# A change to a kernel

A Trainium2 kernel in Tile. Each change is traced through the code before it is run; then its result is given, and at the end why.

## The inputs

From the reference program:

~~~python
kernel_name = 'mk_sandwich_d1_jaxref_r2_320b6b'
_drawn_inputs = setup_inputs
def setup_inputs(seed: int=0):
    np.random.seed(seed)
    _w = jnp.asarray
    def _L0_attn_setup():
        import jax, jax.numpy as jnp
        import numpy as np
        D_MODEL = 512
        NUM_HEADS = 16
        HEAD_DIM = D_MODEL // NUM_HEADS
        ALPHA = 1.0
        key = jax.random.key(seed)
        ks = jax.random.split(key, 9)
        B, T, D = (2, 1024, D_MODEL)
        s = 1.0 / np.sqrt(D)
        inp = {'x': jax.random.normal(ks[0], (B, T, D), dtype=jnp.float32), 'Wq': jax.random.uniform(ks[1], (D, D), jnp.float32, -s, s), 'bq': jax.random.uniform(ks[2], (D,), jnp.float32, -s, s), 'Wk': jax.random.uniform(ks[3], (D, D), jnp.float32, -s, s), 'bk': jax.random.uniform(ks[4], (D,), jnp.float32, -s, s), 'Wv': jax.random.uniform(ks[5], (D, D), jnp.float32, -s, s), 'bv': jax.random.uniform(ks[6], (D,), jnp.float32, -s, s), 'Wo': jax.random.uniform(ks[7], (D, D), jnp.float32, -s, s), 'bo': jax.random.uniform(ks[8], (D,), jnp.float32, -s, s)}
        return inp
    _L0_attn_in = _L0_attn_setup()
    def _L0_ffn_setup():
        import jax, jax.numpy as jnp
        import numpy as np
        IN_FEATURES = 512
        ACT_BITS = 4
        def _hadamard(size: int) -> np.ndarray:
            h = np.array([[1.0]], dtype=np.float64)
            while h.shape[0] < size:
                h = np.block([[h, h], [h, -h]])
            return (h / np.sqrt(size)).astype(np.float32)
        def _quantize_activations(x, bits=ACT_BITS):
            pos = 2 ** (bits - 1) - 1
            neg = 2 ** (bits - 1)
            scale = jnp.clip(jnp.max(jnp.abs(jax.lax.stop_gradient(x)), axis=-1, keepdims=True), 1e-05) / pos
            q = jnp.clip(jnp.round(x / scale), -neg, pos) * scale
            return x + jax.lax.stop_gradient(q - x)
        def _ternary_quantize_ste(w):
            scale = jnp.clip(jnp.mean(jnp.abs(jax.lax.stop_gradient(w)), axis=1, keepdims=True), 1e-05)
            n = w / scale
            tern = jnp.where(n > 0.5, 1.0, jnp.where(n < -0.5, -1.0, 0.0))
            q = tern * scale
            return w + jax.lax.stop_gradient(q - w)
        key = jax.random.key(seed)
        k1, k2 = jax.random.split(key)
        x = jax.random.normal(k1, (8, 4096, IN_FEATURES), dtype=jnp.float32)
        bound = 1.0 / np.sqrt(IN_FEATURES)
        weight = jax.random.uniform(k2, (512, IN_FEATURES), dtype=jnp.float32, minval=-bound, maxval=bound)
        return {'x': x, 'weight': weight}
    _L0_ffn_in = _L0_ffn_setup()
    _d = {'L0_attn_x': _L0_attn_in['x'], 'L0_attn_Wq': _L0_attn_in['Wq'], 'L0_attn_bq': _L0_attn_in['bq'], 'L0_attn_Wk': _L0_attn_in['Wk'], 'L0_attn_bk': _L0_attn_in['bk'], 'L0_attn_Wv': _L0_attn_in['Wv'], 'L0_attn_bv': _L0_attn_in['bv'], 'L0_attn_Wo': _L0_attn_in['Wo'], 'L0_attn_bo': _L0_attn_in['bo'], 'L0_ffn_weight': _L0_ffn_in['weight']}
    _x0 = _d['L0_attn_x']
    _d['L0_attn_x'] = jax.random.normal(jax.random.fold_in(jax.random.key(seed), 1), (8, 1024, 512), dtype=_x0.dtype)
    del _x0
    return _d
def setup_inputs(seed=0):
    import zlib
    import numpy as np
    out = dict(_drawn_inputs(seed))
    spreads = {}
    factors = {}
    for name, (base, spread) in spreads.items():
        noise = np.random.default_rng([zlib.crc32(name.encode()), seed]).standard_normal(out[name].shape)
        drawn = base * np.exp(spread * noise) if base else spread * noise
        out[name] = jnp.asarray(drawn.astype(out[name].dtype))
    for name, factor in factors.items():
        out[name] = (out[name] * factor).astype(out[name].dtype)
    return out
~~~

## The kernel

This version passes the check below.

~~~python
import math
from contextlib import ExitStack
import concourse.bass as bass
import concourse.tile as tile
from concourse import mybir
from concourse.masks import make_identity
from concourse._compat import with_exitstack
F32 = mybir.dt.float32
BF16 = mybir.dt.bfloat16
I32 = mybir.dt.int32
AF = mybir.ActivationFunctionType
ALU = mybir.AluOpType
AX = mybir.AxisListType
P = 128
B, T, D = 8, 1024, 512
H, HD = 16, 32
KD = D // P
CT = 512
NCHUNK = T // CT
TPC = CT // P
HPG = P // HD
NG = H // HPG
EPS = 1e-5
SCALE_MIN = 1e-5
QPOS = 7.0
MASKED = -3.0e38
ROUND = 12582912.0
ROOT_HD = math.sqrt(HD)
SLACK = 1.01
BAND_LIMIT = 12.5
NORM, REST = 3, 12
@with_exitstack
def sandwich_kernel(
    ctx: ExitStack,
    tc: tile.TileContext,
    x: bass.AP,
    wqT: bass.AP,
    bq: bass.AP,
    wkT: bass.AP,
    bk: bass.AP,
    wvT: bass.AP,
    bv: bass.AP,
    woT: bass.AP,
    bo: bass.AP,
    wf: bass.AP,
    had: bass.AP,
    out: bass.AP,
):
    nc = tc.nc
    PSUM = bass.MemoryType.PSUM
    xf = x.rearrange("b t d -> (b t) d")
    of = out.rearrange("b t d -> (b t) d")
    const = ctx.enter_context(tc.tile_pool(name="const", bufs=1))
    ident = const.tile([P, P], F32, name="ident")
    make_identity(nc, ident)
    ident_bf = const.tile([P, P], BF16, name="ident_bf")
    nc.vector.tensor_copy(ident_bf, ident)
    neghalf = const.tile([P, TPC], F32, name="neghalf")
    nc.gpsimd.memset(neghalf, -0.5)
    round_col = const.tile([P, 1], F32, name="round_col")
    nc.gpsimd.memset(round_col, ROUND)
    half1 = const.tile([P, 1], F32, name="half1")
    nc.gpsimd.memset(half1, 0.5)
    ones = const.tile([P, P], F32, name="ones")
    nc.gpsimd.memset(ones, 1.0)
    decay_cols = const.tile([P, 2, 2], F32, name="decay_cols")
    for own in range(2):
        for h in range(2):
            nc.gpsimd.iota(
                decay_cols[:, own, h : h + 1],
                pattern=[[0, 1]],
                base=-(P // 4 + h * P // 2 + (0 if own else P)),
                channel_multiplier=1,
                allow_small_or_imprecise_dtypes=True,
            )
    nc.gpsimd.memset(decay_cols[P // 2 :, 1, 0:1], MASKED)
    head_rows = const.tile([P, HD], BF16, name="head_rows")
    nc.gpsimd.memset(head_rows, 0.0)
    for hh in range(HPG):
        nc.gpsimd.memset(head_rows[hh * HD : (hh + 1) * HD, hh * 8 : (hh + 1) * 8], 1.0)
    bq_sb = const.tile([P, KD], F32, name="bq_sb")
    bk_sb = const.tile([P, KD], F32, name="bk_sb")
    bvT_sb = const.tile([P, KD], F32, name="bvT_sb")
    had_sb = const.tile([P, P], F32, name="had_sb")
    had0_sb = const.tile([P, P], F32, name="had0_sb")
    bqk_step = const.tile([P, 2, 2], F32, name="bqk_step")
    bo2 = const.tile([P, D], F32, name="bo2")
    allmax = const.tile([P, 1], F32, name="allmax")
    nc.gpsimd.memset(allmax, 0.0)
    ternT = const.tile([P, KD, D], BF16, name="ternT")
    wscale_row = const.tile([P, D], F32, name="wscale_row")
    def rstd_of(small, var, n, name):
        r = small.tile([P, n], F32, tag=f"rstd{n}", name=name)
        nc.gpsimd.tensor_scalar(r, var, EPS, None, ALU.add)
        nc.gpsimd.tensor_tensor(r, r, neghalf[:, :n], ALU.pow)
        return r
    def stats(small, src, name):
        st = small.tile([P, 6], F32, tag="st", name=f"st_{name}")
        mv = small.tile([P, 2], F32, tag="mv", name=f"mv_{name}")
        nc.vector.bn_stats(st, src)
        nc.vector.bn_aggr(mv, st)
        return mv
    def norm_in(pools, row0, xnT, t, name):
        xc = pools.row.tile([P, D], F32, tag="xc", name=f"xc_{name}", bufs=2)
        nc.sync.dma_start(xc, xf[row0, :])
        yield
        mv = stats(pools.small, xc, f"n_{name}")
        r = rstd_of(pools.small, mv[:, 1:2], 1, f"rstd_n_{name}")
        xn = pools.row.tile([P, D], F32, tag="xn", name=f"xn_{name}", bufs=1)
        nmr = pools.small.tile([P, 1], F32, tag="nmr", name=f"nmr_{name}")
        nc.gpsimd.tensor_scalar(nmr, mv[:, 0:1], r, -1.0, ALU.mult, ALU.mult)
        nc.scalar.activation(xn, xc, AF.Identity, bias=nmr, scale=r)
        yield
        pt = pools.ps_m.tile([P, KD, P], F32, tag="pm", name=f"xnT_ps_{name}")
        for k in range(KD):
            nc.tensor.transpose(pt[:, k, :], xn[:, k * P : (k + 1) * P], ident)
        nc.scalar.copy(xnT[:, :, t * P : (t + 1) * P], pt)
        yield
    def project(pools, name, lhs, rhs):
        ps = pools.ps_m.tile([P, D], F32, tag="pm", name=f"{name}_ps")
        for k in range(KD):
            nc.tensor.matmul(ps, lhs(k), rhs(k), start=(k == 0), stop=(k == KD - 1))
        return ps
    def project_qk(pools, which, w, bias_sb, dst, xnT, o, n):
        osl = slice(o * P, (o + 1) * P)
        ps = project(pools, f"{which}_{n}_{o}", lambda k: w[:, k, osl], lambda k: xnT[:, k, :])
        nc.scalar.activation(dst[:, o, :], ps, AF.Identity, bias=bias_sb[:, o : o + 1])
    def project_v(pools, w, v, xnT, t, n):
        tsl = slice(t * P, (t + 1) * P)
        ps = project(pools, f"v_{n}_{t}", lambda k: xnT[:, k, tsl], lambda k: w[:, k, :])
        nc.scalar.copy(v[:, t, :], ps)
    def rest(pools, n, row0, oT):
        row, small = pools.row, pools.small
        xr = row.tile([P, D], F32, tag="xr", name=f"xr_{n}", bufs=2)
        nc.sync.dma_start(xr, xf[row0, :])
        yield
        ps = project(pools, f"o_{n}", oT, lambda k: wo_sb[:, k, :])
        yield
        y = row.tile([P, D], F32, tag="y", name=f"y_{n}", bufs=1)
        nc.vector.tensor_tensor(y, ps, bo2, ALU.add)
        mva = stats(small, y, f"a_{n}")
        ra = rstd_of(small, mva[:, 1:2], 1, f"rstd_a_{n}")
        ca = small.tile([P, 1], F32, tag="ca", name=f"ca_{n}")
        nc.gpsimd.tensor_scalar(ca, mva[:, 0:1], ra, -1.0, ALU.mult, ALU.mult)
        yield
        x1 = row.tile([P, D], F32, tag="x1", name=f"x1_{n}", bufs=3)
        nc.vector.scalar_tensor_tensor(x1, y, ra, xr, ALU.mult, ALU.add)
        half = D // 2
        u = row.tile([P, D], F32, tag="u", name=f"u_{n}", bufs=1)
        nc.vector.tensor_tensor(u[:, :half], x1[:, :half], x1[:, half:], ALU.add)
        nc.vector.tensor_tensor(u[:, half:], x1[:, :half], x1[:, half:], ALU.subtract)
        u4 = u.rearrange("p (a b c) -> p a b c", a=2, b=2)
        w = row.tile([P, 2, 2, P], F32, tag="w", name=f"w_{n}", bufs=1)
        nc.vector.tensor_tensor(w[:, :, 0, :], u4[:, :, 0, :], u4[:, :, 1, :], ALU.add)
        nc.vector.tensor_tensor(w[:, :, 1, :], u4[:, :, 0, :], u4[:, :, 1, :], ALU.subtract)
        yield
        pt = pools.ps_m.tile([P, KD, P], F32, tag="pm", name=f"wT_ps_{n}")
        for k in range(KD):
            nc.tensor.transpose(pt[:, k, :], w[:, k // 2, k % 2, :], ident)
        wT = row.tile([P, KD, P], F32, tag="wT", name=f"wT_{n}", bufs=1)
        nc.scalar.copy(wT, pt)
        yield
        xh = pools.ps_m.tile([P, D], F32, tag="pm", name=f"h_{n}_ps")
        for k in range(KD):
            nc.tensor.matmul(
                xh[:, k * P : (k + 1) * P],
                wT[:, k, :],
                had_sb if k else had0_sb,
                start=True,
                stop=True,
            )
        sq = row.tile([P, D], BF16, tag="xh2", name=f"xh2_{n}", bufs=1)
        var = small.tile([P, 1], F32, tag="var", name=f"var_{n}")
        nc.scalar.activation(sq, xh, AF.Square, accum_out=var)
        rb = small.tile([P, 1], F32, tag="rstd1", name=f"rstd_b_{n}")
        nc.gpsimd.tensor_scalar(rb, var, 1.0 / D, EPS, ALU.mult, ALU.add)
        nc.gpsimd.tensor_tensor(rb, rb, neghalf[:, :1], ALU.pow)
        yield
        sc = small.tile([P, 1], F32, tag="sc", name=f"sc_{n}")
        nc.vector.tensor_reduce(sc, xh, AX.X, ALU.max, apply_absolute_value=True)
        nc.vector.tensor_scalar(sc, sc, rb, SCALE_MIN, ALU.mult, ALU.max)
        isc = small.tile([P, 1], F32, tag="isc", name=f"isc_{n}")
        nc.vector.reciprocal(isc, sc)
        nc.vector.tensor_scalar(isc, isc, rb, QPOS, ALU.mult, ALU.mult)
        yield
        qf = row.tile([P, D], F32, tag="qf", name=f"qf_{n}", bufs=1)
        nc.scalar.activation(qf, xh, AF.Identity, bias=round_col, scale=isc)
        qi = row.tile([P, D], BF16, tag="qi", name=f"qi_{n}", bufs=1)
        nc.vector.tensor_scalar(qi, qf, ROUND, QPOS, ALU.subtract, ALU.min)
        yield
        pq = pools.ps_m.tile([P, KD, P], BF16, tag="pm", name=f"qiT_ps_{n}")
        for k in range(KD):
            nc.tensor.transpose(pq[:, k, :], qi[:, k * P : (k + 1) * P], ident_bf)
        qiT = row.tile([P, KD, P], BF16, tag="qiT", name=f"qiT_{n}", bufs=1)
        nc.scalar.copy(qiT, pq)
        yield
        acc = project(pools, f"f_{n}", lambda k: qiT[:, k, :], lambda k: ternT[:, k, :])
        yield
        y2 = row.tile([P, D], F32, tag="y2", name=f"y2_{n}", bufs=1)
        nc.vector.scalar_tensor_tensor(y2, acc, sc, wscale_row, ALU.mult, ALU.mult)
        mvc = stats(small, y2, f"c_{n}")
        rc = rstd_of(small, mvc[:, 1:2], 1, f"rstd_c_{n}")
        cc = small.tile([P, 1], F32, tag="cc", name=f"cc_{n}")
        nc.gpsimd.tensor_scalar(cc, mvc[:, 0:1], rc, -1.0, ALU.mult, ALU.mult)
        nc.gpsimd.tensor_tensor(cc, cc, ca, ALU.add)
        yield
        nc.scalar.activation(y2, y2, AF.Identity, bias=cc, scale=rc)
        nc.gpsimd.tensor_tensor(y2, y2, x1, ALU.add)
        nc.sync.dma_start(of[row0, :], y2)
        yield
    class Pools:
        pass
    def band():
        es = ExitStack()
        pools = Pools()
        pools.row = es.enter_context(tc.tile_pool(name="row", bufs=2))
        pools.small = es.enter_context(tc.tile_pool(name="small", bufs=4))
        big = es.enter_context(tc.tile_pool(name="big", bufs=2))
        wts = es.enter_context(tc.tile_pool(name="wts", bufs=1))
        pools.ps_m = es.enter_context(tc.tile_pool(name="ps_m", bufs=3, space=PSUM))
        ps_s = es.enter_context(tc.tile_pool(name="ps_s", bufs=1, space=PSUM))
        ps_a = es.enter_context(tc.tile_pool(name="ps_a", bufs=1, space=PSUM))
        small, row = pools.small, pools.row
        class Chunk:
            def __init__(self, at):
                self.at = at
                self.b, self.c = divmod(at, NCHUNK)
                self.n = f"{self.b}_{self.c}"
                self.rests = []
        def norm_tile(ch, t):
            if t == 0:
                ch.xnT = big.tile([P, KD, CT], F32, tag="xnT", name=f"xnT_{ch.n}")
            r0 = ch.b * T + ch.c * CT + t * P
            return norm_in(pools, slice(r0, r0 + P), ch.xnT, t, f"{ch.n}_{t}")
        def norms(ch, which, srcs):
            ps = pools.ps_m.tile([P, CT], F32, tag="pm", name=f"n{which}_{ch.n}")
            for g, sq in enumerate(srcs):
                nc.tensor.matmul(
                    ps[g * HD : (g + 1) * HD, :], head_rows, sq, start=True, stop=True
                )
            m = small.tile([P, 1], F32, tag=f"m{which}", name=f"m{which}_{ch.n}")
            nc.vector.tensor_reduce(m, ps, AX.X, ALU.max)
            return m
        def squares(ch, which, src):
            sq = row.tile([P, KD, CT], BF16, tag="sq", name=f"sq{which}_{ch.n}", bufs=1)
            for o in range(0, KD, 2):
                nc.scalar.activation(sq[:, o : o + 2, :], src[:, o : o + 2, :], AF.Square)
            return [sq[:, o, :] for o in range(KD)]
        HB = 2
        HW = HB * P
        class Weight:
            def __init__(self, w, name):
                self.w, self.name = w, name
                self.a11, self.a12 = w[:, :HB, :HW], w[:, HB:, :HW]
                self.a21, self.a22 = w[:, :HB, HW:], w[:, HB:, HW:]
            def combine(self, engine):
                made = []
                for i in (1, 2, 4):
                    made.append(wts.tile([P, HB, HW], F32, name=f"{self.name}_s{i}"))
                s1, s2, s4 = made
                engine.tensor_tensor(s1, self.a21, self.a22, ALU.add)
                engine.tensor_tensor(s2, s1, self.a11, ALU.subtract)
                engine.tensor_tensor(s4, self.a12, s2, ALU.subtract)
                engine.tensor_tensor(self.a21, self.a11, self.a21, ALU.subtract)
                engine.tensor_scalar(self.a22, self.a22, -1.0, None, ALU.mult)
                self.parts = {
                    1: self.a11, 2: self.a12, 3: s4, 4: self.a22, 5: s1, 6: s2, 7: self.a21,
                }
        class Projections:
            ORDER = (1, 2, 6, 7, 5, 4, 3)
            def __init__(self, ch, before):
                self.ch, self.before, self.done = ch, before, 0
                ch.qT = big.tile([P, KD, CT], F32, tag="qT", name=f"qT_{ch.n}")
                ch.kT = big.tile([P, KD, CT], F32, tag="kT", name=f"kT_{ch.n}")
                ch.v = big.tile([P, TPC, D], F32, tag="v", name=f"v_{ch.n}")
            def combine(self, which):
                x = self.ch.xnT
                b11, b12 = x[:, :HB, :HW], x[:, :HB, HW:]
                b21, b22 = x[:, HB:, :HW], x[:, HB:, HW:]
                if which == 0:
                    t = big.tile([P, KD, HB, HW], F32, tag="T", name=f"T_{self.ch.n}", bufs=1)
                    self.t = t
                    nc.gpsimd.tensor_tensor(t[:, 0], b12, b11, ALU.subtract)
                    nc.gpsimd.tensor_tensor(t[:, 1], b22, t[:, 0], ALU.subtract)
                    self.parts = {1: b11, 2: b21, 3: b22, 5: t[:, 0], 6: t[:, 1]}
                else:
                    t = self.t
                    nc.gpsimd.tensor_tensor(t[:, 2], b22, b12, ALU.subtract)
                    nc.gpsimd.tensor_tensor(t[:, 3], t[:, 1], b21, ALU.subtract)
                    self.parts.update({7: t[:, 2], 4: t[:, 3]})
            def product(self):
                ch = self.ch
                kind, at = divmod(self.done, len(self.ORDER))
                self.done += 1
                which = self.ORDER[at]
                name = f"{'qkv'[kind]}{which}_{ch.n}"
                w, x = weights[kind].parts[which], self.parts[which]
                ps = pools.ps_m.tile([P, HB, HW], F32, tag="pm", name=f"{name}_ps")
                for o in range(HB):
                    osl = slice(o * P, (o + 1) * P)
                    for i in range(HB):
                        a, b = (x, w) if kind == 2 else (w, x)
                        nc.tensor.matmul(
                            ps[:, o, :], a[:, i, osl], b[:, i, :], start=(i == 0), stop=(i == HB - 1)
                        )
                dst = (ch.qT, ch.kT, ch.v)[kind]
                lo, hi = slice(0, HB), slice(HB, KD)
                left, right = slice(0, HW), slice(HW, 2 * HW)
                c11, c22 = dst[:, lo, left], dst[:, hi, right]
                c12, c21 = dst[:, lo, right], dst[:, hi, left]
                if kind == 2:
                    c12, c21 = c21, c12
                if which == 1:
                    self.u = row.tile([P, HB, HW], F32, tag="u2", name=f"u2_{name}", bufs=2)
                    if kind == 2:
                        nc.scalar.copy(self.u, ps)
                    else:
                        for o in range(HB):
                            nc.scalar.activation(
                                self.u[:, o, :],
                                ps[:, o, :],
                                AF.Identity,
                                bias=(bq_sb, bk_sb)[kind][:, o : o + 1],
                            )
                elif which == 2:
                    nc.vector.tensor_tensor(c11, ps, self.u, ALU.add)
                elif which == 6:
                    nc.vector.tensor_tensor(self.u, ps, self.u, ALU.add)
                elif which == 7:
                    self.u3 = row.tile([P, HB, HW], F32, tag="u3", name=f"u3_{name}", bufs=1)
                    if kind == 2:
                        nc.vector.tensor_tensor(self.u3, ps, self.u, ALU.add)
                    else:
                        for o in range(HB):
                            nc.vector.scalar_tensor_tensor(
                                self.u3[:, o, :],
                                ps[:, o, :],
                                bqk_step[:, kind, o : o + 1],
                                self.u[:, o, :],
                                ALU.add,
                                ALU.add,
                            )
                elif which == 5:
                    nc.vector.tensor_tensor(c22, ps, self.u3, ALU.add)
                    nc.vector.tensor_tensor(self.u, ps, self.u, ALU.add)
                elif which == 4:
                    nc.vector.tensor_tensor(c21, ps, self.u3, ALU.add)
                else:
                    nc.vector.tensor_tensor(c12, ps, self.u, ALU.add)
            def square(self):
                ch = self.ch
                self.sq = squares(ch, "k", ch.kT) if self.done >= 14 else squares(ch, "q", ch.qT)
            def bound(self):
                ch, before = self.ch, self.before
                if self.done < 14:
                    ch.mq = norms(ch, "q", self.sq)
                    return
                ch.mk = norms(ch, "k", self.sq)
                self.multiply()
            def multiply(self):
                ch, before = self.ch, self.before
                if ch.c:
                    mk = small.tile([P, 1], F32, tag="mkb", name=f"mkb_{ch.n}")
                    nc.vector.tensor_tensor(mk, ch.mk, before.mk, ALU.max)
                    mb = small.tile([P, 1], F32, tag="mb", name=f"mb_{ch.n}")
                    nc.vector.tensor_tensor(mb, ch.mq, before.mq, ALU.max)
                    nc.vector.tensor_tensor(mb, mb, mk, ALU.mult)
                    nc.vector.tensor_tensor(allmax, allmax, mb, ALU.max)
                else:
                    mk = ch.mk
                m2 = small.tile([P, 1], F32, tag="m2", name=f"m2_{ch.n}")
                nc.vector.tensor_tensor(m2, ch.mq, mk, ALU.mult)
                self.diag = diagonal(m2, ch.n)
            def shift(self):
                ch = self.ch
                shift = small.tile([P, 1], F32, tag="shift", name=f"shift_{ch.n}")
                nc.gpsimd.tensor_tensor(shift, spread_max(self.diag, ch.n), half1, ALU.pow)
                nc.gpsimd.tensor_scalar(shift, shift, -SLACK, -0.5, ALU.mult, ALU.add)
                nc.gpsimd.tensor_scalar(shift, shift, ROUND, None, ALU.add)
                nc.gpsimd.tensor_scalar(shift, shift, ROUND, None, ALU.subtract)
                ch.bias = small.tile([P, 2, 2], F32, tag="bias", name=f"bias_{ch.n}")
                nc.gpsimd.tensor_scalar(ch.bias, decay_cols, shift, None, ALU.add)
        def diagonal(col, n):
            diag = row.tile([P, P], F32, tag="diag", name=f"diag_{n}", bufs=1)
            nc.vector.tensor_scalar(diag, ident, col, None, ALU.mult)
            return diag
        def spread_max(diag, n):
            ps = pools.ps_m.tile([P, P], F32, tag="pm", name=f"m_ps_{n}")
            nc.tensor.matmul(ps, ones, diag, start=True, stop=True)
            m = small.tile([P, 1], F32, tag="spread", name=f"spread_{n}")
            nc.vector.tensor_reduce(m, ps, AX.X, ALU.max)
            return m
        class Unit:
            def __init__(self, ch, before, u):
                self.ch, self.before = ch, before
                self.half, self.g = divmod(u, NG)
                self.oT = ch.oT[self.half]
                self.n = f"{ch.n}_{self.half}_{self.g}"
                self.first = ch.c == 0 and self.half == 0
            def keys(self, which):
                m = 2 * self.half + which
                return (self.before, TPC - 1) if m < 0 else (self.ch, m)
            PARTS = ((0, 0, 2 * P, P), (-1, 0, P, 0), (1, P, P, 3 * P))
            def parts(self):
                return [p for p in self.PARTS if not (self.first and p[0] < 0)]
            def scores(self):
                ch, g = self.ch, self.g
                q0 = 2 * self.half * P
                s = ps_s.tile([P, HPG, 4 * P], F32, tag="s", name=f"s_{self.n}")
                for which, qc, w, sc in self.parts():
                    kc, at = self.keys(which)
                    for hh in range(HPG):
                        hsl = slice(hh * HD, (hh + 1) * HD)
                        nc.tensor.matmul(
                            s[:, hh, sc : sc + w],
                            kc.kT[hsl, g, at * P : (at + 1) * P],
                            ch.qT[hsl, g, q0 + qc : q0 + qc + w],
                            start=True,
                            stop=True,
                        )
                pr = big.tile([P, HPG, 2, 2, P], F32, tag="pr", name=f"pr_{self.n}")
                s5 = s.rearrange("p h (r o c) -> p h r o c", r=2, o=2)
                for own in range(2):
                    r0 = 1 if self.first and not own else 0
                    for h in range(2):
                        cols = slice(h * P // 2, (h + 1) * P // 2)
                        nc.scalar.activation(
                            pr[:, :, r0:, own, cols],
                            s5[:, :, r0:, own, cols],
                            AF.Exp,
                            bias=ch.bias[:, own, h : h + 1],
                        )
                self.pr = pr
            def mask(self):
                own = self.pr[:, :, :, 1, :]
                nc.gpsimd.affine_select(
                    out=own,
                    in_=own,
                    compare_op=ALU.is_ge,
                    fill=0.0,
                    base=0,
                    pattern=[[0, HPG], [0, 2], [1, P]],
                    channel_multiplier=-1,
                )
            def add_keys(self):
                self.both = big.tile([P, HPG, 2, P], F32, tag="both", name=f"both_{self.n}", bufs=1)
                pr, r0 = self.pr, 1 if self.first else 0
                nc.gpsimd.tensor_tensor(
                    self.both[:, :, r0:], pr[:, :, r0:, 0, :], pr[:, :, r0:, 1, :], ALU.add
                )
                if self.first:
                    nc.scalar.copy(self.both[:, :, 0], pr[:, :, 0, 1, :])
            def values(self):
                av = ps_a.tile([P, 2, 2 * P], F32, tag="av", name=f"av_{self.n}")
                pr = self.pr.rearrange("p h r o c -> p h (r o c)")
                parts = self.parts()
                for at_part, (which, qc, w, sc) in enumerate(parts):
                    kc, at = self.keys(which)
                    for hh in range(HPG):
                        h = self.g * HPG + hh
                        nc.tensor.matmul(
                            av[hh * HD : (hh + 1) * HD, 0, qc : qc + w],
                            kc.v[:, at, h * HD : (h + 1) * HD],
                            pr[:, hh, sc : sc + w],
                            start=(at_part == 0),
                            stop=(at_part == len(parts) - 1),
                            skip_group_check=True,
                        )
                for hh in range(HPG):
                    nc.tensor.matmul(
                        av[hh * HD : (hh + 1) * HD, 1, :],
                        ones[:, :HD],
                        self.both[:, hh].rearrange("p r c -> p (r c)"),
                        start=True,
                        stop=True,
                        skip_group_check=True,
                    )
                self.av = av
            def divide(self):
                av = self.av
                nblk = 2 * P // HD
                st = row.tile([P, nblk, HD], F32, tag="st", name=f"sumT_{self.n}", bufs=1)
                nc.vector.transpose(st.rearrange("p b c -> p (b c)"), av[:, 1, :])
                rc = small.tile([P, nblk], F32, tag="rc", name=f"rc_{self.n}")
                nc.vector.reciprocal(rc, st[:, :, 0])
                rn = row.tile([P, nblk, HD], F32, tag="rn", name=f"rn_{self.n}", bufs=1)
                nc.vector.transpose(rn, rc.unsqueeze(2).to_broadcast([P, nblk, HD]))
                nc.vector.tensor_tensor(
                    self.oT[:, self.g, :], av[:, 0, :], rn.rearrange("p b c -> p (b c)"), ALU.mult
                )
        chunks = [Chunk(at) for at in range(B * NCHUNK)]
        def start_rest(ch, t):
            half, tt = divmod(t, 2)
            oT = ch.oT[half]
            r0 = ch.b * T + ch.c * CT + t * P
            return rest(
                pools,
                f"{ch.n}_{t}",
                slice(r0, r0 + P),
                lambda k: oT[:, k, tt * P : (tt + 1) * P],
            )
        x0 = big.tile([P, TPC, D], F32, tag="pr", name="x0")
        for t in range(TPC):
            nc.sync.dma_start(x0[:, t, :], xf[t * P : (t + 1) * P, :])
        ahead_norms = [norm_tile(chunks[1], t) for t in range(TPC)]
        for g in ahead_norms[:3]:
            next(g)
        wq_sb, wk_sb, wv_sb, wf_sb = load_weights(wts, big)
        weights = [Weight(w, n) for w, n in ((wq_sb, "wq"), (wk_sb, "wk"), (wv_sb, "wv"))]
        ch = chunks[0]
        ch.xnT = big.tile([P, KD, CT], F32, tag="xnT", name=f"xnT_{ch.n}")
        mv = small.tile([P, TPC, 2], F32, tag="mv4", name="mv_x0", bufs=1)
        for t in range(TPC):
            st = small.tile([P, 6], F32, tag="st", name=f"st_x0_{t}")
            nc.vector.bn_stats(st, x0[:, t, :])
            nc.vector.bn_aggr(mv[:, t, :], st)
        r = rstd_of(small, mv[:, :, 1], TPC, "rstd_x0")
        for t in range(TPC):
            xn = row.tile([P, D], F32, tag="xn", name=f"xn_{ch.n}_{t}", bufs=1)
            nc.vector.tensor_scalar(
                xn, x0[:, t, :], mv[:, t, 0:1], r[:, t : t + 1], ALU.subtract, ALU.mult
            )
            pt = pools.ps_m.tile([P, KD, P], F32, tag="pm", name=f"xnT_ps_{ch.n}_{t}")
            for k in range(KD):
                nc.tensor.transpose(pt[:, k, :], xn[:, k * P : (k + 1) * P], ident)
            nc.scalar.copy(ch.xnT[:, :, t * P : (t + 1) * P], pt)
        first = Projections(ch, None)
        prep = prepare(pools, wf_sb)
        transposing = None
        for i in range(3 * KD):
            if i in (1, 3, 5, 7):
                transposing = ahead_norms.pop(0)
                if i == 7:
                    next(transposing)
                next(transposing)
            which, o = divmod(i, KD)
            if which == 0:
                project_qk(pools, "k", wk_sb, bk_sb, ch.kT, ch.xnT, o, ch.n)
            elif which == 1:
                project_qk(pools, "q", wq_sb, bq_sb, ch.qT, ch.xnT, o, ch.n)
            else:
                project_v(pools, wv_sb, ch.v, ch.xnT, o, ch.n)
            if i == 1:
                prepare_q(wq_sb)
                nc.gpsimd.tensor_tensor(bqk_step[:, 0], bq_sb[:, HB:], bq_sb[:, :HB], ALU.subtract)
                nc.gpsimd.tensor_tensor(bqk_step[:, 1], bk_sb[:, HB:], bk_sb[:, :HB], ALU.subtract)
            if i == KD - 1:
                weights[1].combine(nc.gpsimd)
                sqk = squares(ch, "k", ch.kT)
            elif i == KD:
                ch.mk = norms(ch, "k", sqk)
            elif i == 2 * KD - 1:
                weights[0].combine(nc.gpsimd)
                first.sq = squares(ch, "q", ch.qT)
            elif i == 2 * KD:
                ch.mq = norms(ch, "q", first.sq)
                first.multiply()
            elif i == 2 * KD + 1:
                first.shift()
            if i in (2, 4, 6, 8):
                next(transposing)
            if i >= 2 * KD - 1:
                next(prep)
        for _ in prep:
            pass
        def steps(gen, count):
            for _ in range(count):
                if gen is not None:
                    next(gen)
        def products(proj, count):
            for _ in range(count):
                if proj:
                    proj.product()
        def ahead(gens):
            held = None
            for g in gens:
                next(g)
                if held:
                    yield held
                held = g
            yield held
            while True:
                yield None
        norms_due = ahead(norm_tile(ch, t) for ch in chunks[2:] for t in range(TPC))
        rests_due = ahead(start_rest(ch, t) for ch in chunks for t in range(TPC))
        unit = None
        rest_a = rest_b = None
        for at, ch in enumerate(chunks):
            before = chunks[at - 1] if ch.c else None
            nxt = chunks[at + 1] if at + 1 < len(chunks) else None
            proj = Projections(nxt, ch if nxt.c else None) if nxt else None
            ch.oT = [
                big.tile([P, NG, 2 * P], F32, tag="oT", name=f"oT_{ch.n}_{half}")
                for half in range(2)
            ]
            for u in range(0, 2 * NG, 2):
                new = Unit(ch, before, u)
                new.scores()
                if proj and u == 0:
                    proj.combine(0)
                if unit:
                    unit.values()
                    unit.divide()
                unit = new
                steps(rest_a, 1)
                unit.mask()
                unit.add_keys()
                if proj and u == 0:
                    proj.combine(1)
                products(proj, 1)
                norm = next(norms_due)
                steps(norm, 1)
                products(proj, 1)
                rest_b = rest_a
                steps(rest_b, 1)
                rest_a = next(rests_due) if at or u >= 4 else None
                steps(rest_a, 1)
                if proj and u == 6:
                    proj.bound()
                steps(rest_b, 1)
                steps(rest_a, 1)
                if at == 0 and u == 0:
                    weights[2].combine(nc.vector)
                new = Unit(ch, before, u + 1)
                new.scores()
                if proj and u == 6:
                    proj.shift()
                products(proj, 1)
                steps(rest_b, 1)
                new.mask()
                steps(rest_a, 1)
                if proj and u == 2:
                    proj.square()
                unit.values()
                new.add_keys()
                unit.divide()
                unit = new
                steps(rest_b, 1)
                steps(rest_a, 1)
                steps(norm, 1)
                products(proj, 1)
                if proj and u == 2:
                    proj.bound()
                products(proj, 2 if u == 6 else 1)
                steps(rest_a, 1)
                if proj and u == 4:
                    proj.square()
                steps(rest_a, 1)
            if at == len(chunks) - 2:
                okm = spread_max(diagonal(allmax, "all"), "all")
                nc.vector.tensor_scalar(ok, okm, (BAND_LIMIT / SLACK) ** 2, None, ALU.is_le)
        unit.values()
        unit.divide()
        tails = {"r": rest_a, "a": next(rests_due), "b": next(rests_due)}
        for which in "rrarbarabraabaabbabababbabb":
            next(tails[which])
        es.close()
    def general():
        es = ExitStack()
        pools = Pools()
        pools.row = es.enter_context(tc.tile_pool(name="g_row", bufs=2))
        pools.small = es.enter_context(tc.tile_pool(name="g_small", bufs=4))
        big = es.enter_context(tc.tile_pool(name="g_big", bufs=2))
        pools.ps_m = es.enter_context(tc.tile_pool(name="g_ps_m", bufs=3, space=PSUM))
        ps_s = es.enter_context(tc.tile_pool(name="g_ps_s", bufs=2, space=PSUM))
        ps_a = es.enter_context(tc.tile_pool(name="g_ps_a", bufs=1, space=PSUM))
        small, row = pools.small, pools.row
        gw = es.enter_context(tc.tile_pool(name="g_w", bufs=1))
        wq_sb, wk_sb, wv_sb = (
            load_weight(w, n, nc.sync, gw) for w, n in ((wqT, "g_wq"), (wkT, "g_wk"), (wvT, "g_wv"))
        )
        prepare_q(wq_sb, False)
        decay = big.tile([P, T], F32, name="decay", bufs=1)
        nc.gpsimd.iota(
            decay,
            pattern=[[1, T]],
            base=P - T,
            channel_multiplier=-1,
            allow_small_or_imprecise_dtypes=True,
        )
        nc.gpsimd.affine_select(
            out=decay,
            in_=decay,
            compare_op=ALU.is_ge,
            fill=MASKED,
            base=T - P,
            pattern=[[-1, T]],
            channel_multiplier=1,
        )
        def attention(ib, qT, kTs, vs):
            nb = ib + 1
            width = nb * P
            qsl = slice((ib % TPC) * P, (ib % TPC + 1) * P)
            sums = small.tile([P, H], F32, tag="sums", name=f"g_sums_{ib}")
            av = ps_a.tile([P, NG, P], F32, tag="av", name=f"g_av_{ib}")
            for g in range(NG):
                prs = []
                mx = small.tile([P, HPG], F32, tag="mx", name=f"g_mx_{ib}_{g}")
                for hh in range(HPG):
                    hsl = slice(hh * HD, (hh + 1) * HD)
                    s = ps_s.tile([P, T], F32, tag="s", name=f"g_s_{ib}_{g}_{hh}")
                    for c in range(ib // TPC + 1):
                        w = min(CT, width - c * CT)
                        nc.tensor.matmul(
                            s[:, c * CT : c * CT + w],
                            qT[hsl, g, qsl],
                            kTs[c][hsl, g, :w],
                            start=True,
                            stop=True,
                        )
                    pr = row.tile([P, T], F32, tag="pr", name=f"g_pr_{ib}_{g}_{hh}", bufs=5)
                    prs.append(pr)
                    nc.vector.tensor_tensor_reduce(
                        out=pr[:, :width],
                        in0=s[:, :width],
                        in1=decay[:, T - width :],
                        scale=1.0,
                        scalar=MASKED,
                        op0=ALU.add,
                        op1=ALU.max,
                        accum_out=mx[:, hh : hh + 1],
                    )
                nc.vector.tensor_scalar(mx, mx, -1.0, None, ALU.mult)
                for hh in range(HPG):
                    h = g * HPG + hh
                    nc.scalar.activation(
                        prs[hh][:, :width],
                        prs[hh][:, :width],
                        AF.Exp,
                        bias=mx[:, hh : hh + 1],
                        accum_out=sums[:, h : h + 1],
                    )
                for jb in range(nb):
                    pt = pools.ps_m.tile([P, HPG, P], F32, tag="pm", name=f"g_pT_ps_{ib}_{g}_{jb}")
                    for hh in range(HPG):
                        nc.tensor.transpose(pt[:, hh, :], prs[hh][:, jb * P : (jb + 1) * P], ident)
                    prT = row.tile([P, HPG, P], F32, tag="prT", name=f"g_prT_{ib}_{g}_{jb}", bufs=3)
                    nc.vector.tensor_copy(prT, pt)
                    for hh in range(HPG):
                        h = g * HPG + hh
                        nc.tensor.matmul(
                            av[hh * HD : (hh + 1) * HD, g, :],
                            vs[jb // TPC][:, jb % TPC, h * HD : (h + 1) * HD],
                            prT[:, hh, :],
                            start=(jb == 0),
                            stop=(jb == nb - 1),
                        )
            nc.vector.reciprocal(sums, sums)
            rsw = row.tile([P, H, HD], F32, tag="rsw", name=f"g_rsw_{ib}", bufs=1)
            nc.vector.tensor_copy(rsw, sums.unsqueeze(2).to_broadcast([P, H, HD]))
            rp = pools.ps_m.tile([P, NG, P], F32, tag="pm", name=f"g_rp_{ib}")
            for g in range(NG):
                nc.tensor.matmul(
                    rp[:, g, :],
                    rsw[:, g * HPG : (g + 1) * HPG, :].rearrange("p h d -> p (h d)"),
                    ident,
                    start=True,
                    stop=True,
                )
            rn = row.tile([P, NG, P], F32, tag="rn", name=f"g_rn_{ib}", bufs=1)
            nc.scalar.copy(rn, rp)
            oT = row.tile([P, NG, P], F32, tag="oT", name=f"g_oT_{ib}", bufs=2)
            nc.vector.tensor_tensor(oT, av, rn, ALU.mult)
            return oT
        with tc.For_i(0, B, 1) as b:
            kTs, vs = [], []
            for c in range(NCHUNK):
                n = f"g_{c}"
                xnT = big.tile([P, KD, CT], F32, tag="xnT", name=f"xnT_{n}", bufs=1)
                for t in range(TPC):
                    row0 = bass.ds(b * T + (c * CT + t * P), P)
                    for _ in norm_in(pools, row0, xnT, t, f"{n}_{t}"):
                        pass
                qT = big.tile([P, KD, CT], F32, tag="qT", name=f"qT_{n}", bufs=1)
                kT = big.tile([P, KD, CT], F32, tag="kT", name=f"kT_{n}")
                v = big.tile([P, TPC, D], F32, tag="v", name=f"v_{n}")
                kTs.append(kT)
                vs.append(v)
                for o in range(KD):
                    project_qk(pools, "k", wk_sb, bk_sb, kT, xnT, o, n)
                    project_qk(pools, "q", wq_sb, bq_sb, qT, xnT, o, n)
                for t in range(TPC):
                    project_v(pools, wv_sb, v, xnT, t, n)
                for t in range(TPC):
                    ib = c * TPC + t
                    oT = attention(ib, qT, kTs, vs)
                    for _ in rest(
                        pools, f"g_{ib}", bass.ds(b * T + ib * P, P), lambda k: oT[:, k, :]
                    ):
                        pass
        es.close()
    def load_weight(w, name, dma, pool, tag=None):
        s = pool.tile([P, KD, D], F32, name=name, **({"tag": tag} if tag else {}))
        for k in range(KD):
            dma.dma_start(s[:, k, :], w[k * P : (k + 1) * P, :])
        return s
    wo_sb = const.tile([P, KD, D], F32, name="wo_sb")
    def load_weights(wts, big):
        wk_sb = load_weight(wkT, "wk_sb", nc.scalar, wts)
        nc.scalar.dma_start(bk_sb, bk)
        nc.scalar.dma_start(bq_sb, bq)
        wq_sb = load_weight(wqT, "wq_sb", nc.sync, wts)
        wf_sb = load_weight(wf, "wf_sb", nc.sync, big, "pr")
        wv_sb = load_weight(wvT, "wv_sb", nc.sync, wts)
        for k in range(KD):
            nc.sync.dma_start(wo_sb[:, k, :], woT[k * P : (k + 1) * P, :])
        nc.sync.dma_start(bvT_sb, bv.rearrange("(k p) -> p k", p=P))
        nc.sync.dma_start(bo2, bo.partition_broadcast(P))
        nc.sync.dma_start(had_sb, had[0:P, 0:P])
        return wq_sb, wk_sb, wv_sb, wf_sb
    def prepare_q(wq_sb, bias=True):
        for k in range(KD):
            nc.scalar.mul(wq_sb[:, k, :], wq_sb[:, k, :], 1.0 / ROOT_HD)
        if bias:
            nc.gpsimd.tensor_scalar(bq_sb, bq_sb, 1.0 / ROOT_HD, None, ALU.mult)
    def prepare(pools, wf_sb):
        row, w = pools.row, wf_sb
        ws = const.tile([P, KD], F32, name="wscale")
        nc.vector.tensor_reduce(ws, w, AX.X, ALU.add, apply_absolute_value=True)
        nc.vector.tensor_scalar(ws, ws, 1.0 / D, SCALE_MIN, ALU.mult, ALU.max)
        hi = const.tile([P, KD], F32, name="wscale_hi")
        lo = const.tile([P, KD], F32, name="wscale_lo")
        nc.vector.tensor_scalar(hi, ws, 0.5, None, ALU.mult)
        nc.vector.tensor_scalar(lo, ws, -0.5, None, ALU.mult)
        diag = row.tile([P, KD, P], F32, tag="u", name="wdiag", bufs=1)
        terns = []
        for k in range(KD):
            below = row.tile([P, D], F32, tag="y", name=f"below_{k}", bufs=1)
            nc.vector.tensor_scalar(below, w[:, k, :], lo[:, k : k + 1], None, ALU.is_lt)
            tern = row.tile([P, D], BF16, tag=("qi", "qiT")[k % 2], name=f"tern_{k}", bufs=1)
            nc.vector.scalar_tensor_tensor(
                tern, w[:, k, :], hi[:, k : k + 1], below, ALU.is_gt, ALU.subtract
            )
            nc.vector.tensor_scalar(
                diag[:, k, :], ident, ws[:, k : k + 1], 1.0 / QPOS, ALU.mult, ALU.mult
            )
            terns.append(tern)
            if k % 2:
                yield
                for kk in (k - 1, k):
                    pt = pools.ps_m.tile([P, KD, P], BF16, tag="pm", name=f"ternT_ps_{kk}")
                    for i in range(KD):
                        nc.tensor.transpose(pt[:, i, :], terns[kk][:, i * P : (i + 1) * P], ident_bf)
                    nc.vector.tensor_copy(ternT[:, :, kk * P : (kk + 1) * P], pt)
        yield
        nc.vector.tensor_copy(had0_sb, had_sb)
        nc.vector.memset(had0_sb[:, 0:1], 0.0)
        pr = pools.ps_m.tile([P, D], F32, tag="pm", name="wscale_ps")
        nc.tensor.matmul(pr, ones, diag.rearrange("p k q -> p (k q)"), start=True, stop=True)
        nc.vector.tensor_copy(wscale_row, pr)
        bvw = row.tile([P, KD, P], F32, tag="wT", name="bvw", bufs=1)
        nc.vector.tensor_copy(bvw, bvT_sb.unsqueeze(2).to_broadcast([P, KD, P]))
        yield
        ps = project(pools, "bo2", lambda k: bvw[:, k, :], lambda k: wo_sb[:, k, :])
        nc.vector.tensor_tensor(bo2, ps, bo2, ALU.add)
        yield
    ok = const.tile([P, 1], I32, name="ok")
    with tc.manual_schedule():
        band()
    flag = nc.values_load(ok[0:1, 0:1], min_val=0, max_val=1)
    with tc.If(flag < 1):
        general()
def _hadamard(size):
    import numpy as np
    h = np.array([[1.0]], dtype=np.float64)
    while h.shape[0] < size:
        h = np.block([[h, h], [h, -h]])
    return (h / np.sqrt(size)).astype(np.float32)
def kernel(**inputs):
    import numpy as np
    import concourse.bacc as bacc
    from concourse.bass_utils import run_bass_kernel_spmd
    i = {k.split("_", 2)[2]: np.asarray(a) for k, a in inputs.items()}
    given = {
        "x": i["x"],
        "wqT": i["Wq"].T,
        "bq": i["bq"].reshape(KD, P).T,
        "wkT": i["Wk"].T,
        "bk": i["bk"].reshape(KD, P).T,
        "wvT": i["Wv"].T,
        "bv": i["bv"],
        "woT": i["Wo"].T,
        "bo": i["bo"],
        "wf": i["weight"],
        "had": _hadamard(D),
    }
    nc = bacc.Bacc("TRN2", target_bir_lowering=False, num_devices=1)
    arrays, args = {}, []
    for name, a in given.items():
        a = np.ascontiguousarray(a)
        arrays[f"in_{name}"] = a
        args.append(
            nc.dram_tensor(f"in_{name}", a.shape, mybir.dt.from_np(a.dtype), kind="ExternalInput").ap()
        )
    args.append(nc.dram_tensor("out_0", (B, T, D), F32, kind="ExternalOutput").ap())
    with tile.TileContext(nc) as tc:
        sandwich_kernel(tc, *args)
    r = run_bass_kernel_spmd(nc, [arrays], core_ids=[0])
    return r.results[0]["out_0"]
~~~

## The check

Each version is built for the chip and then run in the instruction-level simulator with its race detector on. The run must end, and the outputs must be finite and agree with the reference within bounds. A version can fail by a data race, a semaphore race, a deadlock, NaN or inf, wrong values, a read of memory that it has not written, or a refusal by the build. The simulator fills memory that was never written with NaN and refuses most reads of bytes that still belong to an earlier tile. Tile gives a tile its slot at its first write; tiles of one tag take their slots in the order in which the code first writes them, while other ready work may be reordered; a deadlock over slots is found when the kernel is built.

## Change 1, to the kernel above

~~~diff
--- before.py
+++ after.py
@@ -28,7 +28,7 @@
 ROOT_HD = math.sqrt(HD)
 SLACK = 1.01
 BAND_LIMIT = 12.5
-NORM, REST = 3, 12
+NORM, REST = 3, 13
 @with_exitstack
 def sandwich_kernel(
     ctx: ExitStack,
@@ -198,6 +198,7 @@
         yield
         y2 = row.tile([P, D], F32, tag="y2", name=f"y2_{n}", bufs=1)
         nc.vector.scalar_tensor_tensor(y2, acc, sc, wscale_row, ALU.mult, ALU.mult)
+        yield
         mvc = stats(small, y2, f"c_{n}")
         rc = rstd_of(small, mvc[:, 1:2], 1, f"rstd_c_{n}")
         cc = small.tile([P, 1], F32, tag="cc", name=f"cc_{n}")
@@ -269,7 +270,7 @@
         class Projections:
             ORDER = (1, 2, 6, 7, 5, 4, 3)
             def __init__(self, ch, before):
-                self.ch, self.before, self.done = ch, before, 0
+                self.ch, self.before, self.done, self.undrained = ch, before, 0, []
                 ch.qT = big.tile([P, KD, CT], F32, tag="qT", name=f"qT_{ch.n}")
                 ch.kT = big.tile([P, KD, CT], F32, tag="kT", name=f"kT_{ch.n}")
                 ch.v = big.tile([P, TPC, D], F32, tag="v", name=f"v_{ch.n}")
@@ -289,7 +290,6 @@
                     nc.gpsimd.tensor_tensor(t[:, 3], t[:, 1], b21, ALU.subtract)
                     self.parts.update({7: t[:, 2], 4: t[:, 3]})
             def product(self):
-                ch = self.ch
                 kind, at = divmod(self.done, len(self.ORDER))
                 self.done += 1
                 which = self.ORDER[at]
@@ -303,6 +303,10 @@
                         nc.tensor.matmul(
                             ps[:, o, :], a[:, i, osl], b[:, i, :], start=(i == 0), stop=(i == HB - 1)
                         )
+                self.undrained.append((kind, which, ps, name))
+            def drain(self):
+                ch = self.ch
+                kind, which, ps, name = self.undrained.pop(0)
                 dst = (ch.qT, ch.kT, ch.v)[kind]
                 lo, hi = slice(0, HB), slice(HB, KD)
                 left, right = slice(0, HW), slice(HW, 2 * HW)
@@ -571,6 +575,10 @@
             for _ in range(count):
                 if proj:
                     proj.product()
+        def drains(proj, count):
+            for _ in range(count):
+                if proj:
+                    proj.drain()
         def ahead(gens):
             held = None
             for g in gens:
@@ -608,9 +616,11 @@
                 if proj and u == 0:
                     proj.combine(1)
                 products(proj, 1)
+                drains(proj, 1)
                 norm = next(norms_due)
                 steps(norm, 1)
                 products(proj, 1)
+                drains(proj, 1)
                 rest_b = rest_a
                 steps(rest_b, 1)
                 rest_a = next(rests_due) if at or u >= 4 else None
@@ -629,6 +639,8 @@
                 steps(rest_b, 1)
                 new.mask()
                 steps(rest_a, 1)
+                steps(rest_b, 1)
+                drains(proj, 1)
                 if proj and u == 2:
                     proj.square()
                 unit.values()
@@ -639,9 +651,12 @@
                 steps(rest_a, 1)
                 steps(norm, 1)
                 products(proj, 1)
+                drains(proj, 1)
                 if proj and u == 2:
                     proj.bound()
-                products(proj, 2 if u == 6 else 1)
+                for _ in range(2 if u == 6 else 1):
+                    products(proj, 1)
+                    drains(proj, 1)
                 steps(rest_a, 1)
                 if proj and u == 4:
                     proj.square()
@@ -652,7 +667,7 @@
         unit.values()
         unit.divide()
         tails = {"r": rest_a, "a": next(rests_due), "b": next(rests_due)}
-        for which in "rrarbarabraabaabbabababbabb":
+        for which in "rrrarbarabraabaabbababbabbab":
             next(tails[which])
         es.close()
     def general():
~~~

### Trace

1. The diff, in order.
- `REST` goes from 12 to 13. No printed line reads it.
- `rest` gains a `yield` between the write of `y2` (tag `y2`, `bufs=1`) and `stats(small, y2, ...)`.
- `Projections` gains `undrained`. `product` loses `ch = self.ch` and keeps the matmuls into a `pm` PSUM tile. `drain` takes over the reads of `ps` (tags `u2`, `u3`; `qT`, `kT`, `v`).
- `drains` is added, with five call sites. The third drain follows one new `steps(rest_b, 1)`.
- The tail string goes from 27 to 28 characters.

2. Does `product` still have a `ch`? It reads it in `name = f"{'qkv'[kind]}{which}_{ch.n}"`. With the local gone, Python takes `band`'s `ch`, which is bound by `ch = chunks[0]` and by `for at, ch in enumerate(chunks)`. It is then the current chunk instead of the next one. For at=0 the name is `q1_0_0` instead of `q1_0_1`. Each chunk drives one projection, so the names stay distinct, and `q1_0_0_ps` differs from `q_0_0_0_ps`. The destination comes from `drain`'s own `ch = self.ch`. Only labels move.

3. Do drains match products? Per u there are 1+1+1+1+1 products, and one more at u=6: 5, 10, 15, 21. The drains are 1, 1, 1, 1 and one per pass of the last loop, so also 21. FIFO order with `pop(0)` keeps the chain of `self.u` and `self.u3`. At u=2, `square` runs with done=8 and drained=8, and qT is complete at 7. At the end of u=4, done=15 and drained=15, and kT is complete at 14. The drain stands before `square`, so no unwritten part is squared.

4. Does the held third product exhaust `pm` (`bufs=3`)? The segments of the new `rest` are: 1 xr; 2 o matmul; 3 y; 4 x1, u, w; 5 wT; 6 xh; 7 sc; 8 qf, qi; 9 qiT; 10 acc; 11 y2; 12 stats c, cc; 13 final add and output DMA. In a middle trip, rest_b does 9, rest_a does 2 (o tile), rest_b does 10 (acc), and rest_a does 3 (o tile read). At u=6 `bound` takes and reads one tile while only the o tile is held. Then `shift` takes and reads one beside acc. The third product makes acc plus product, two tiles. Segment 11 reads acc, segments 4 and 12 touch no `pm` tile, then comes the drain. The peak is two; three slots hold it. The banks are 4 for `s`, 1 for `av` and 3 for `pm`, still 8.

5. Are the step counts in the loop right? A rest tile gets 1 step from `ahead`, 6 as rest_a in its own trip (segments 2 to 7), 1 at the start of the next trip (8), then as rest_b 9, 10, 11, the new 12, and 13 after `unit.divide()`. That makes 13 nexts for 13 yields, without `StopIteration`. Tile `y2` is written at 11, read at 12 and 13, and the next tile's segment 11 comes a trip later. One slot is enough inside the loop. `x1` (3 slots) has at most two live, and `ca` (4 slots) two.

6. Is the new split right on data? `stats` reads the same `y2` after its write, and Tile tracks that dependence. `ca` now lives through 12. No operand changes engine or memory, and `drain` uses the same instructions as before.

7. Tail counts. The states on entry are r at 7 segments, and a and b at 1 each from `ahead`. Rest tiles taken are 2 at at=0 and 4×15 after, so 62, and the two last make 64. Needed now: r 6, a 12, b 12, which is 30 characters. The string `rrrarbarabraabaabbababbabbab` splits as `rrrarbarabraabaabb` (r 6, a 7, b 5) and `ababbabbab` (a 4, b 6). The sums are r 6, a 11, b 11. The old string had r 5, a 11, b 11, right for 12 segments. Hence a and b stop after segment 12. `nc.sync.dma_start(of[row0, :], y2)` is never emitted for t=2 and t=3 of chunk 15, so 256 rows of `out` stay unwritten.

8. Tail order on slots. The first 18 characters give: r8, r9, r10, a2, r11, b2, a3, r12, a4, b3, r13, a5, a6, b4, a7, a8, b5, b6. Tag `y`: a4 reads y_a before b3 writes y_b. Tag `w`: a5 reads w_a before b4. Tag `wT`: a6 reads it before b5. Tag `pm` holds at most two. These all close.

9. The last ten characters give a9, b7, a10, b8, b9, a11, b10, b11, a12, b12. Tag `qi`: a9 reads qi_a before b8. Tag `qiT`: a10 reads qiT_a before b9. Tag `y2`: a11 writes y2_a, b11 writes y2_b, and a12 runs `nc.vector.bn_stats` on y2_a only afterwards. Can y2_b get a slot at b11? The tag has `bufs=1`, the slot is taken at the first write, and y2_a is released only after all its accessors, a12's `bn_stats` included. Both instructions are on VectorE. The Trainium skill's PSUM page says that the ScalarE, VectorE and GpSimdE queues are strict FIFO. So b11's `scalar_tensor_tensor` waits for a release that needs an instruction behind it in the same queue.

10. Could the order be exchanged? `band()` runs inside `with tc.manual_schedule():`, whose body is not printed. By its name the written order stands, which makes the cycle certain. The old string shows the care this needs: its last ten `abababbabb` give a9, b7, a10, b8, a11, b9, b10, a12, b11, b12 under the old numbering, where segment 11 both writes y2 and reads its statistics and segment 12 is its last use. There a12 precedes b11. The new numbering too would need a12 before b11, and a13 is never issued.

11. Weighing. Two faults stand in the tail: a slot cycle on tag `y2`, met when slots are assigned at build, and 256 output rows never stored, met only at the comparison (probably as NaN, since unwritten memory is NaN). The slot cycle comes first if written order is kept. If the scheduler were free to move a12 ahead, the missing rows would still fail the run. The forecast is a deadlock over the single `y2` slot, found at the build.

Verdict before the run: it deadlocks (chance of passing: 2 in 100).

### Result

The version deadlocked.

~~~text
DeadlockException: Deadlock detected!
Tile y2_7_1_3_15074 (needed by I-15075, InstTensorScalarPtr from kernel.py::200) is waiting for a slot of tag 'y2' of pool 'row' (bufs=1); all of that tag's slots are held by y2_7_1_2_15067.
If the tiles on a line above must be live at the same time, raise bufs= for their tag or give some of them another tag.
  line 911, in kernel: with tile.TileContext(nc) as tc:
~~~

## Trying a fix

Step 9 found this: the message's `y2_7_1_3` is b11's tile at line 200, waiting for the one `y2` slot that a11's `y2_7_1_2` holds. Step 7 names the string's missing steps. The repair puts a12 and a13 before b11, then b12 and b13.

~~~diff
--- before.py
+++ after.py
@@ -668,5 +668,5 @@
         unit.divide()
         tails = {"r": rest_a, "a": next(rests_due), "b": next(rests_due)}
-        for which in "rrrarbarabraabaabbababbabbab":
+        for which in "rrrarbarabraabaabbabababababbb":
             next(tails[which])
         es.close()
~~~

The last twelve characters now give a9, b7, a10, b8, a11, b9, a12, b10, a13, b11, b12, b13, so `y2` passes on after its last use and both tiles are stored. The totals are r 6, a 12, b 12. The risk is another single slot: a9 precedes b8 for `qi`, a10 precedes b9 for `qiT`, and `pm` holds at most two tiles across yields. A fault in the loop hidden by the build stop remains possible, but the recount finds none. Chance of passing: 93 in 100.

The patched version passed the check.

The run confirms that the new step string builds and passes; the patched version was not run on a chip. The patch cures the fault: a finishes with `y2` before b first writes it, and both tiles reach their stores. It gives up nothing of change 1, whose new `yield`, drains and third-drain step all stay. A second `y2` slot alone would not mend it: the thirteenth segments would still be missing.

## Why change 1 failed

The deciding rule is that a tile takes its slot at its first write and frees it only after its last accessor. The check's text states the first half, the message shows the held slot, and the written letters fix the order.

Before the change, the write of `y2` and its statistics were one segment, and the old tail put a's last use ahead of b's first write.

The second rule is that a generator emits only what its `next` calls reach, so a missing letter drops a store without any error from Python.

On a chip. The build stops while the instructions are being ordered, so no program exists and nothing reaches a chip.

The trace in hindsight. Step 9 decided it, and the counts of steps 5 and 7 hold: the string had r 6, a 11, b 11, where 6, 12, 12 are needed.

Step 10 rested on the unprinted body of `manual_schedule`, taken by its name. The message fits written order there, and that doubt is settled only as far as this build goes.

The second fault of step 7, the store of two tiles (256 rows) never emitted, is real in the code. Its effect was not run, and "probably as NaN" stays a guess. The patched version does not have it, since a and b each reach segment 13. Its pass also supports the closings on names, drains and `pm` slots in steps 2 to 4, and the loop counts of step 5, whose lines it keeps.

To carry over. When a `yield` is added to a generator driven by a hand-written step string, recount the letters for each tile and replay the string for every tag that now lives across the new boundary. Where the written order is kept and the tag has `bufs=1`, as `y2` has, a tile's uses on the engine that first writes the next tile must come before that write.
